# Mixed graph neural network layer with windowed edge segment sums

A Trainium2 kernel in raw Bass, and a series of changes to it. Each change is traced through the code, then its result is given.

The kernel runs 200,000 edges through in 196 chunks of 1,024 and sums messages per destination node in windows of 48 nodes. SP loads edge attributes, the Pool engine gathers table rows, ACT applies the Relu, DVE builds one-hot and weighted matrices, and PE multiplies eight tiles per chunk into one PSUM bank. DVE then adds 48-column parts of that bank to `sums` at an offset loaded from `base_row`. Of the chunks, 176 use two alternating banks `acc_ps`, and 20 early ones use `acc_e`. A degree loop runs before this and the output matmuls with normalisation run after it; counting semaphores, some started with a credit, order all engines.

## The inputs

The reference program's inputs, by name, type and shape:

~~~text
x: float32 [6250, 64]
src: int32 [200000]
dst: int32 [200000]
edge_attr_64: float32 [200000, 64]
edge_weight: float32 [200000]
L0_gnn_weights: float32 [5]
L0_gnn_Wgcn: float32 [64, 64]
L0_gnn_bgcn: float32 [64]
L0_gnn_Wsage_s: float32 [64, 64]
L0_gnn_Wsage_n: float32 [64, 64]
L0_gnn_bsage: float32 [64]
L0_gnn_gin_eps: float32 []
L0_gnn_Wgin: float32 [64, 64]
L0_gnn_bgin: float32 [64]
L0_gnn_Wgc1: float32 [64, 64]
L0_gnn_Wgc2: float32 [64, 64]
L0_gnn_bgc: float32 [64]
L0_gnn_Wedge: float32 [64, 64]
L0_gnn_bedge: float32 [64]
~~~

## The kernel

This version passes the check below. Parts that the changes do not touch are left out, as marked.

~~~python
from contextlib import ExitStack
import concourse.bass as bass
import numpy as np
from concourse import mybir
F32 = mybir.dt.float32
BF16 = mybir.dt.bfloat16
I32 = mybir.dt.int32
U32 = mybir.dt.uint32
ALU = mybir.AluOpType
ACT = mybir.ActivationFunctionType
AX = mybir.AxisListType
P = 128
N, D = 6250, 64
E = 200000
TILES = 8
CHUNK = P * TILES
CHUNKS = -(-E // CHUNK)
LAST_START = E - CHUNK
LAST_OLD = (CHUNKS - 1) * CHUNK - LAST_START
UNROLL = 4
STEPS = CHUNKS // UNROLL
EARLY = 20
LATE = CHUNKS - EARLY
LATE_STEPS = LATE // UNROLL
WINDOW = 48
WINDOWS = -(-N // WINDOW)
NT = -(-N // P)
NPAD = P * NT
SUMS = NPAD + WINDOW
TROW = D + 4
BLOCK = D + TROW
BITS = WINDOW.bit_length()
SHIFTED = NT + NT
PAD = 1 << (BITS - 1)
TURNS = 4
FAR = 1.0e6
EPS = 1e-5
GROUP = 7
assert CHUNKS == STEPS * UNROLL and EARLY % UNROLL == 0 and EARLY <= LATE_STEPS and NT >= WINDOW and NT % GROUP == 0 and 2 * PAD > WINDOW
def build(nc, x, src, dst, edge_attr, edge_weight, mix, Wgcn, bgcn, Wsage_s, Wsage_n, bsage,
          gin_eps, Wgin, bgin, Wgc1, Wgc2, bgc, Wedge, bedge, out):
    ctx = ExitStack()
    with ctx:
        def sb(name, shape, dt=F32):
            return ctx.enter_context(nc.sbuf_tensor(name, shape, dt))
        def pb(name, shape):
            return ctx.enter_context(nc.psum_tensor(name, shape, F32))
        def sem(name):
            return ctx.enter_context(nc.semaphore(name))
        table = nc.dram_tensor("node_table", [NPAD, TROW], F32, kind="Internal").ap()
        LOW, HIGH = P, CHUNKS - P
# ... lines 52 to 59 left out
        FEATS, HOTS = UNROLL * TILES * BLOCK, UNROLL * TILES * 3 * WINDOW
        ring = sb("ring", [P, FEATS + HOTS])
        feat = ring[:, 0:FEATS].rearrange("p (u j b) -> p u j b", u=UNROLL, b=BLOCK)
        hot = ring[:, FEATS:FEATS + HOTS].rearrange("p (u j k n) -> p u j k n", u=UNROLL, k=3, n=WINDOW)
        attr_flat = attr[:, :, :, :].rearrange("p u j b -> p (u j b)")
        row_far = ring[:, SUMS + 12 * D:SUMS + 12 * D + CHUNK]
        signs = ring[:, 0:TURNS * CHUNK // 2].bitcast(BF16).rearrange("p (k e) -> p k e", k=TURNS)
        row_dst = attr_flat[:, 0:2 * CHUNK].rearrange("p (g e) -> p g e", g=2)
        least = sb("least", [P, 2])
        most = sb("most", [P, 2])
        unfit = sb("unfit", [P, 2])
        unfit_any = sb("unfit_any", [P, 1])
        fits = sb("fits", [P, 1])
# ... lines 73 to 85 left out
        minus_mid = sb("minus_mid", [P, 1])
        at = SUMS + 12 * D + CHUNK
        assert FEATS <= SUMS and at + EARLY * TILES <= FEATS + HOTS
        early_idx = ring[:, at:at + EARLY * TILES].bitcast(U32).rearrange("p (c j) -> p c j", j=TILES)
        win_off = sb("win_off", [P, 1])
        zero = sb("zero", [P, 1])
        at = TURNS * CHUNK // 2
        def piece(n):
            nonlocal at
            at += n
            return ring[:, at - n:at]
        slots, cuts, row_starts = piece(WINDOW), piece(WINDOW + 1), piece(P + 2)
        at_least = piece(2 * (P + 2)).rearrange("p (g n) -> p g n", g=2)
# ... lines 99 to 119 left out
        ends = np.cumsum(sizes).tolist()
        early = sb("early", [P, ends[-1]])
        feat_e, attr_e, hot_e, high_e, low_e = (early[:, b - n:b] for b, n in zip(ends, sizes))
        feat_e, attr_e, low_e = (t.rearrange("p (j n) -> p j n", j=TILES) for t in (feat_e, attr_e, low_e))
        hot_e = hot_e.rearrange("p (j k n) -> p j k n", j=TILES, k=3)
        src_all = high_e.bitcast(I32)
        kept = early[:, 0:TURNS * CHUNK].rearrange("p (k e) -> p k e", k=TURNS)
        xT = sb("xT", [D + 1, P])
        x_tile = sb("x_tile", [P, D])
        W_in = ring[:, SUMS:SUMS + 7 * D].rearrange("p (k d) -> p k d", d=D)
        b_in = ring[0:D + 1, SUMS + 7 * D:SUMS + 12 * D].rearrange("p (k d) -> p k d", d=D)
        mix_sb = sb("mix_sb", [P, 5])
        eps_sb = sb("eps_sb", [P, 1])
# ... lines 133 to 139 left out
        h_tmp = ring[:, NT * D:(NT + 4 * GROUP) * D].rearrange("p (k t d) -> p k t d", k=4, d=D)
        squares = attr_flat[:, 0:2 * GROUP * D].rearrange("p (s t d) -> p s t d", s=2, d=D)
        mean = sb("mean", [P, NT])
        var = sb("var", [P, NT])
        psum = pb("psum", [P, 8 * 512])
        bank = [psum[:, k * 512:(k + 1) * 512] for k in range(8)]
        acc_ps, flip_ps, misc_ps, x_ps, node_ps = bank[0:2], bank[2:4], bank[4], bank[2][0:D, 0:P], bank[3][:, 0:D]
        acc_e, root_ps = bank[7], bank[4]
        w_ps = psum[:, 0:1024], psum[:, 5 * 512:7 * 512]
        deg_ps = bank[7][:, 0:2 * NT].rearrange("p (k t) -> p k t", t=NT)
        sum_ps = [psum[:, s * 2048:s * 2048 + GROUP * D].rearrange("p (t c) -> p t c", c=D) for s in range(2)]
        pair_ps = [psum[:, s * 2048 + 512:s * 2048 + 512 + GROUP * 2 * D].rearrange("p (t c) -> p t c", c=2 * D)
                   for s in range(2)]
# ... lines 153 to 159 left out
        pool_chain = sem("pool_chain")
        unfit_ready, unfit_counted = sem("unfit_ready"), sem("unfit_counted")
        base_ready, base_flipped, base_stored = sem("base_ready"), sem("base_flipped"), sem("base_stored")
        rows_ready, flipped, flip_used = sem("rows_ready"), sem("flipped"), sem("flip_used")
        dst_flip_used = sem("dst_flip_used")
        src_wrapped, w_lifted = sem("src_wrapped"), sem("w_lifted")
        cuts_set, sign_done, weight_done = sem("cuts_set"), sem("sign_done"), sem("weight_done")
        deg_chain, windows_moved = sem("deg_chain"), sem("windows_moved")
        deg_product, deg_added = sem("deg_product"), sem("deg_added")
        root_in, root_out = sem("root_in"), sem("root_out")
        table_ready, table_stored = sem("table_ready"), sem("table_stored")
        tile_taken, x_flipped, x_flip_used, ones_row = sem("tile_taken"), sem("x_flipped"), sem("x_flip_used"), sem("ones_row")
        node_product, node_taken = sem("node_product"), sem("node_taken")
# ... lines 173 to 188 left out
        centred, squared, var_ready, root_ready = sem("centred"), sem("squared"), sem("var_ready"), sem("root_ready")
        out_ready, stored = sem("out_ready"), sem("stored")
        FLIPS = 3 * 2 * (TILES // 4)
        DST_FLIPS = FLIPS // 3
        GROUPS = NT // GROUP
        ALONE = NT - LATE_STEPS
        SIGNS = 2 * (WINDOW + 1)
        def node_tile(i):
            return ALONE + i
        block = ctx.enter_context(nc.Block())
        def flip_place(t, g, n, half):
            return t[:, g * P:g * P + n, 4 * half:4 * half + 4].rearrange("p c j -> p j c")
        def flip_of(q, n):
            return flip_ps[(q - 1) % 2].rearrange("p (j c) -> p j c", j=4)[:, :, 0:n]
        def first_windows(eng, c, n):
            return nc.values_load_multi_w_load_instructions(
                base_row[0:1, bass.ds(c, n)], engines=(eng.engine,), min_val=0, max_val=N - 1,
                skip_runtime_bounds_check_because="destinations are nodes")[1]
        def window_at(first, v):
            return nc.s_assert_within(first + v * WINDOW, 0, NPAD,
                                      skip_runtime_bounds_check_because="first is 0 in all passes but the first")
        def rows_of(t, c0, c1):
            return t[c0 * CHUNK:c1 * CHUNK].rearrange("(c e) -> c e", e=CHUNK)
        def load_rows(eng, t, rows, loaded):
            eng.dma_start(rows[:, 0, :], rows_of(t, 0, P)).then_inc(loaded, 16)
            full = CHUNKS - 1 - P
            cut = full - full % 16
            eng.dma_start(rows[0:cut, 1, :], rows_of(t, P, P + cut)).then_inc(loaded, 16)
            eng.dma_start(rows[cut:full, 1, :], rows_of(t, P + cut, P + full)).then_inc(loaded, 16)
            eng.dma_start(rows[full:full + 1, 1, :],
                          t[LAST_START:E].rearrange("(a e) -> a e", a=1)).then_inc(loaded, 16)
        ROWS_LOADED = 4 * 16
        def node_rows(t, rows):
            full = N // NT
            cut = full - full % 16
            v = t[0:full * NT, :].rearrange("(p t) d -> p t d", t=NT)
            rest = N - full * NT
            return ((v[0:cut], rows[0:cut]), (v[cut:full], rows[cut:full]),
                    (t[full * NT:N, :].rearrange("(p t) d -> p t d", p=1), rows[full:full + 1, 0:rest]))
        X_LOADED = 3 * 16
        @block.sync
        def _(sp):
# ... lines 231 to 242 left out
            with sp.Fori(0, n_pass) as v:
                def load_attributes(i, u):
                    start = (i * UNROLL + u + EARLY) * CHUNK
                    if u == UNROLL - 1:
                        start = nc.s_assert_within(
                            start - (i // (LATE_STEPS - 1)) * ((CHUNKS - 1) * CHUNK - LAST_START), min_val=0,
                            max_val=LAST_START, skip_runtime_bounds_check_because="the last chunk is moved back")
                    sp.wait_ge(relu_ready, v * LATE + i * UNROLL + u + 1)
                    sp.dma_start(attr[:, u, :, :].rearrange("p j d -> p (j d)"),
                                 edge_attr[bass.ds(start, CHUNK), :].rearrange(
                                     "(p j) d -> p (j d)", p=P)).then_inc(attr_loaded[u], 16)
# ... lines 254 to 282 left out
        def _(pool):
# ... lines 284 to 315 left out
            with pool.Fori(0, n_pass) as v:
                with pool.Fori(0, LATE_STEPS) as i:
                    for u in range(UNROLL):
                        it = v * LATE + i * UNROLL + u
                        pool.wait_ge(staged, it + 1)
                        pool.wait_ge(chunk_product, it + 1)
                        pool.sem_inc(gathers_begun, 1)
                        for j in range(TILES):
# ... lines 324 to 328 left out
        def _(act):
# ... lines 330 to 338 left out
            for g, n in groups:
                nc.scalar.copy(w_ps[g][0:n], row_w[0:n, g]).then_inc(w_lifted, 1)
            q = DST_FLIPS
            for to in (e_w, e_src):
# ... lines 343 to 352 left out
            nc.scalar.copy(idx[:, :, :], e_src[:, EARLY:EARLY + UNROLL]).then_inc(staged, UNROLL)
            nc.scalar.copy(e_src[:, CHUNKS:CHUNKS + UNROLL], e_src[:, EARLY:EARLY + UNROLL]).then_inc(src_wrapped, 1)
            act.wait_ge(src_wrapped, 1)
            for t in range(ALONE):
                act.wait_ge(x_flipped, t + 1)
                if t == 0:
                    act.wait_ge(ones_row, 1)
                nc.scalar.copy(xT[0:D], x_ps).then_inc(x_flip_used, 1)
                act.wait_ge(node_product, t + 1)
                nc.scalar.copy(h_node[:, t], node_ps).then_inc(node_taken, 1)
            act.wait_ge(base_stored, 1)
            n_pass = act.value_load(passes[0:1, 0:1], min_val=1, max_val=WINDOWS)
            with act.Fori(0, n_pass) as v:
                act.wait_ge(cuts_set, v + 1)
                for n in range(WINDOW + 1):
                    for g, rows in groups:
                        k = 2 * n + g
                        if k >= TURNS:
                            act.wait_ge(sign_done, v * SIGNS + (k - TURNS + 1))
                        nc.scalar.activation(signs[0:rows, k % TURNS], row_dst[0:rows, g], ACT.Sign, bias=cuts[0:rows, n:n + 1],
                                             scale=-1.0, accum_out=signed[0:rows, g, n:n + 1]).then_inc(sign_done, 1)
            act.wait_ge(zero_ready, 1)
            nc.scalar.copy(sums[:, 0], zero[:, 0:1].to_broadcast([P, SUMS])).then_inc(sums_zeroed, 1)
            act.wait_ge(root_in, 1)
            nc.scalar.activation(deg_root[:], deg_max[:, 0], ACT.Sqrt).then_inc(root_out, 1)
            act.sem_inc(relu_ready, UNROLL)
            act.sem_inc(early_relu_ready, 1)
            act.wait_ge(consts, 8)
            act.wait_ge(early_gathered, EARLY * TILES * 16)
            with act.Fori(0, n_pass) as v:
                def late_step(i, early):
                    for u in range(UNROLL):
                        act.wait_ge(gathered[u], (v * LATE_STEPS + i + 1) * (16 * TILES))
                        nc.scalar.copy(idx[:, u], e_src[:, (i + 1) * UNROLL + u + EARLY]).then_inc(staged, 1)
                        if u == 0:
                            step = v * LATE_STEPS + i + ALONE
                            act.wait_ge(node_product, step)
                            was = nc.s_assert_within(node_tile(i - 1) + (LATE_STEPS - 1 - i) // (LATE_STEPS - 1) * LATE_STEPS, ALONE,
                                                     NT - 1, skip_runtime_bounds_check_because="the tile before, or the last one")
                            nc.scalar.copy(h_node[:, bass.ds(was, 1)].rearrange("p t d -> p (t d)"), node_ps).then_inc(node_taken, 1)
                            act.wait_ge(x_flipped, step + 1)
                            nc.scalar.copy(xT[0:D], x_ps).then_inc(x_flip_used, 1)
                            after = nc.s_assert_within(node_tile(i + 1) - i // (LATE_STEPS - 1) * LATE_STEPS, ALONE, NT - 1,
                                                       skip_runtime_bounds_check_because="the next tile, or the first one")
                            nc.scalar.copy(x_tile[:], table_sb[:, bass.ds(after, 1), 0:D].rearrange("p t d -> p (t d)")
                                           ).then_inc(tile_taken, 1)
                        act.wait_ge(summed_in, v * LATE + i * UNROLL + u + 1)
                        nc.scalar.activation(feat[:, u, :, 0:D], attr[:, u], ACT.Relu).then_inc(relu_ready, 1)
                        if early and u == 1:
                            act.wait_ge(early_summed, v * EARLY + i + 1)
                            nc.scalar.activation(feat_e[:, :, 0:D], attr_e, ACT.Relu).then_inc(early_relu_ready, 1)
                with act.Fori(0, EARLY) as i:
                    act.wait_ge(src_all_loaded, (v * EARLY + i + 1) * 16)
                    nc.scalar.activation(high_e, src_all, ACT.Square, bias=minus_mid[:]).then_inc(distance_ready, 1)
                    act.wait_ge(early_product, v * EARLY + i + 1)
                    nc.scalar.copy(feat_e[:, :, D:2 * D], early_x[:, i]).then_inc(early_copied, 1)
                    late_step(i, True)
                with act.Fori(EARLY, LATE_STEPS) as i:
                    late_step(i, False)
            act.wait_ge(node_product, n_pass * LATE_STEPS + ALONE)
            nc.scalar.copy(h_node[:, NT - 1], node_ps).then_inc(node_taken, 1)
            for g in range(GROUPS + 1):
                if g < GROUPS:
                    act.wait_ge(centred, g + 1)
                    nc.scalar.activation(squares[:, g % 2], h[:, g * GROUP:(g + 1) * GROUP], ACT.Square).then_inc(squared, 1)
                if g > 0:
                    tiles = slice((g - 1) * GROUP, g * GROUP)
# ... lines 420 to 423 left out
        def _(dve):
            chain = [0]
            def link(ins):
                chain[0] += 1
                ins.then_inc(dve_chain, 1)
                dve.wait_ge(dve_chain, chain[0])
            dve.sem_inc(added, 2 * 3)
            dve.sem_inc(early_added, 3)
            nc.vector.memset(zero[:], 0.0).then_inc(zero_ready, 1)
            nc.vector.memset(sums[:, 1], 0.0).then_inc(sums_zeroed, 1)
            nc.vector.memset(eps_ln[:], EPS)
            nc.vector.memset(xT[D:D + 1], 1.0).then_inc(ones_row, 1)
            nc.vector.memset(deg_node, 0.0)
# ... lines 437 to 453 left out
            nc.vector.scalar_tensor_tensor(out=row_dst[0:HIGH, 1], in0=raw_dst[0:HIGH, 1], scalar=base[0:HIGH, 1:2],
                                           in1=row_far[0:HIGH], op0=ALU.subtract, op1=ALU.add).then_inc(base_ready, 1)
            dve.wait_ge(base_flipped, 1)
            nc.vector.tensor_copy(base_row[:], misc_ps[0:1, P:P + CHUNKS]).then_inc(base_stored, 1)
            q = 0
            for g, n in groups:
# ... lines 460 to 468 left out
            def scaled(to, of, by):
                return nc.vector.tensor_scalar(to, of, by, None, ALU.mult)
            def plus(to, of, by):
                return nc.vector.scalar_tensor_tensor(out=to, in0=of, scalar=by, in1=to, op0=ALU.mult, op1=ALU.add)
# ... lines 473 to 489 left out
            def window(v, count):
                nc.vector.tensor_scalar(e_tmp[:], e_dst[:], win_off[:, 0:1], -1.0, ALU.subtract, ALU.max).then_inc(pass_step, 1)
                dve.wait_ge(pass_step, count + v * 3 + 1)
                nc.vector.tensor_scalar(e_win[:], e_tmp[:], float(WINDOW), None, ALU.min).then_inc(pass_step, 1)
                nc.vector.tensor_scalar(win_off[:], win_off[:], float(WINDOW), None, ALU.add).then_inc(pass_step, 1)
                dve.wait_ge(pass_step, count + v * 3 + 3)
                dve.sem_inc(windows_set, 1)
# ... lines 497 to 500 left out
            DEG_LINKS = 6 + 4 * BITS
            with dve.Fori(0, n_pass) as v:
                before = dve.snap(v * DEG_LINKS)
                links = [0]
                def then(ins):
                    links[0] += 1
                    ins.then_inc(deg_chain, 1)
                    dve.wait_ge(deg_chain, before + links[0])
# ... lines 509 to 518 left out
                    then(nc.vector.tensor_scalar(bit[:, k], rest, float(1 << k), None, ALU.is_ge))
                    then(nc.vector.scalar_tensor_tensor(out=rest, in0=bit[:, k], scalar=-float(1 << k), in1=rest,
                                                        op0=ALU.mult, op1=ALU.add))
                then(nc.vector.tensor_scalar(bit_off, bit, -1.0, 1.0, ALU.mult, ALU.add))
                for n in range(WINDOW):
                    for g, rows in groups:
                        k = 2 * n + g
                        if k >= TURNS:
                            dve.wait_ge(weight_done, v * 2 * WINDOW + (k - TURNS + 1))
                        nc.vector.scalar_tensor_tensor(
                            out=kept[0:rows, k % TURNS], in0=row_dst[0:rows, g], scalar=slots[0:rows, n:n + 1], in1=w_ps[g][0:rows],
                            op0=ALU.is_equal, op1=ALU.mult, accum_out=window_deg[0:rows, 0, g, 0, PAD + n:PAD + n + 1]
                        ).then_inc(weight_done, 1)
                dve.wait_ge(sign_done, (v + 1) * SIGNS)
                dve.wait_ge(weight_done, (v + 1) * 2 * WINDOW)
                for g, rows in groups:
                    last = nc.vector.tensor_tensor(out=window_deg[0:rows, 0, g, 1, PAD:PAD + WINDOW], in0=signed[0:rows, g, 1:],
                                                   in1=signed[0:rows, g, 0:WINDOW], op=ALU.subtract)
                then(last)
                for turn, k in enumerate(reversed(range(BITS))):
                    of, to = window_deg[:, turn % 2], window_deg[:, 1 - turn % 2]
# ... lines 540 to 546 left out
                    if k:
                        then(last)
                last.then_inc(windows_moved, 1)
                dve.wait_ge(deg_product, v + 1)
                for t in (at_node, slots, cuts):
# ... lines 552 to 554 left out
            nc.vector.tensor_scalar(deg_max[:, 0], deg_node[:, 0], 1.0, None, ALU.max)
            nc.vector.tensor_scalar(deg_max[:, 1], deg_node[:, 1], 0.5, 1.0, ALU.mult, ALU.max).then_inc(root_in, 1)
            dve.wait_ge(root_in, 1)
            link(nc.vector.reciprocal(inv_count[:], deg_max[:, 1]))
# ... lines 559 to 561 left out
            nc.vector.tensor_copy(table_sb[:, :, D:D + 1], inv_root[:, :].unsqueeze(2)).then_inc(table_ready, 1)
            dve.wait_ge(sums_zeroed, 2)
            dve.wait_ge(early_gathered, EARLY * TILES * 16)
            link(nc.vector.memset(win_off[:], 0.0))
            with dve.Fori(0, n_pass) as v:
                window(v, 0)
                def late_step(i, early):
                    firsts = first_windows(dve, EARLY + i * UNROLL, UNROLL)
                    def features(u):
                        c = i * UNROLL + u + EARLY
                        it = v * LATE + i * UNROLL + u
                        turn = v * LATE_STEPS + i + 1
                        dve.wait_ge(chunk_product, it + 1)
                        window_hots(hot[:, u], c).then_inc(hot_made, 1)
                        dve.wait_ge(hot_made, it + 1)
                        weigh(hot[:, u], 1, e_w[:, c])
                        dve.wait_ge(gathered[u], turn * (16 * TILES))
                        nc.vector.tensor_tensor(out=wroot[:, u], in0=e_w[:, c], in1=feat[:, u, :, 2 * D],
                                                op=ALU.mult).then_inc(wroot_ready, 1)
                        dve.wait_ge(attr_loaded[u], turn * 16)
                        nc.vector.tensor_tensor(out=attr[:, u], in0=attr[:, u], in1=feat[:, u, :, D:2 * D],
                                                op=ALU.add).then_inc(summed_in, 1)
                        dve.wait_ge(wroot_ready, it + 1)
                        weigh(hot[:, u], 2, wroot[:, u]).then_inc(hots_ready, 1)
                    def add(u):
                        it = v * LATE + i * UNROLL + u
                        dve.wait_ge(chunk_product, it + 1 + UNROLL)
                        if u == 0:
                            dve.wait_ge(early_added, (v * EARLY + (i if early else EARLY) + 1) * 3)
                        dve.wait_ge(added, (it + 2) * 3)
                        add_sums(acc_ps[u % 2], firsts[u], added)
                    if early:
                        dve.wait_ge(distance_ready, v * EARLY + i + 1)
                        nc.vector.tensor_scalar(high_e, high_e, (NT // 2 + 0.5) ** 2, None, ALU.is_lt).then_inc(high_ready, 1)
                    for u in range(UNROLL):
                        features(u)
                        if u:
                            add(u - 1)
                        if early and u == 1:
                            early_features(i)
                    add(UNROLL - 1)
                    if early:
                        first, = first_windows(dve, i, 1)
                        dve.wait_ge(early_product, v * EARLY + i + 2)
                        dve.wait_ge(added, (v * LATE + (i + 1) * UNROLL + 2) * 3)
                        add_sums(acc_e, first, early_added)
                def add_sums(acc, first, done):
                    to = bass.ds(window_at(first, v), WINDOW)
                    for of, k, part in ((slice(0, P), 0, 1), (slice(D, P), 1, 0), (slice(0, D), 1, 2)):
                        ps = slice(D, P) if part == 2 else of
                        nc.vector.tensor_tensor(out=sums[of, k, to], in0=sums[of, k, to],
                                                in1=acc[ps, part * WINDOW:(part + 1) * WINDOW], op=ALU.add).then_inc(done, 1)
                def window_hots(to, c):
                    return nc.vector.tensor_tensor(
                        out=to[:, :, 0], in0=e_win[:, c].unsqueeze(2).to_broadcast([P, TILES, WINDOW]),
                        in1=iota_b[:, 0:WINDOW].unsqueeze(1).to_broadcast([P, TILES, WINDOW]), op=ALU.is_equal)
                def weigh(to, k, by):
                    return nc.vector.tensor_tensor(out=to[:, :, k], in0=to[:, :, 0],
                                                   in1=by.unsqueeze(2).to_broadcast([P, TILES, WINDOW]), op=ALU.mult)
                def early_features(c):
                    n = v * EARLY + c
                    count = dve.snap(n * 5)
                    steps = [0]
                    def then(ins):
                        steps[0] += 1
                        ins.then_inc(early_chain, 1)
                        dve.wait_ge(early_chain, count + steps[0])
                    by_tile = root_ps[:, 0:TILES * (NT + 1)].rearrange("p (j n) -> p j n", j=TILES)
                    dve.wait_ge(roots_product, n + 2)
                    then(nc.vector.scalar_tensor_tensor(out=low_src[:], in0=by_tile[:, :, NT], scalar=float(-NT),
                                                        in1=e_src[:, c], op0=ALU.mult, op1=ALU.add))
                    then(nc.vector.tensor_tensor(
                        out=low_e, in0=low_src[:, :].unsqueeze(2).to_broadcast([P, TILES, NT]),
                        in1=iota_b[:, :].unsqueeze(1).to_broadcast([P, TILES, NT]), op=ALU.is_equal))
                    then(nc.vector.tensor_tensor(out=low_e, in0=by_tile[:, :, 0:NT], in1=low_e, op=ALU.mult))
                    then(nc.vector.tensor_reduce(out=root_src[:], in_=low_e, axis=AX.X, op=ALU.add))
                    dve.wait_ge(early_copied, n + 1)
                    dve.wait_ge(attr_e_loaded, (n + 1) * 16)
                    nc.vector.tensor_tensor(out=attr_e, in0=attr_e, in1=feat_e[:, :, D:2 * D],
                                            op=ALU.add).then_inc(early_summed, 1)
                    dve.wait_ge(early_product, n + 1)
                    window_hots(hot_e, c)
                    then(nc.vector.tensor_tensor(out=wroot_e[:], in0=e_w[:, c], in1=root_src[:], op=ALU.mult))
                    weigh(hot_e, 1, e_w[:, c])
                    weigh(hot_e, 2, wroot_e[:, :]).then_inc(early_hots_ready, 1)
                with dve.Fori(0, EARLY) as i:
                    late_step(i, True)
                with dve.Fori(EARLY, LATE_STEPS) as i:
                    late_step(i, False)
            def per_node(t, tiles):
                return t[:, tiles].unsqueeze(2).to_broadcast([P, GROUP, D])
            def combine(g):
                tiles, s = slice(g * GROUP, (g + 1) * GROUP), g % 2
                t0, t1 = h_tmp[:, 2 * s], h_tmp[:, 2 * s + 1]
                dve.wait_ge(out_product, g + 1)
                nc.vector.tensor_tensor(out=t0, in0=pair_ps[s][:, :, 0:D], in1=per_node(inv_root, tiles), op=ALU.mult)
                nc.vector.tensor_tensor(out=h[:, tiles], in0=sum_ps[s], in1=h_node[:, tiles], op=ALU.add)
                nc.vector.tensor_tensor(out=t1, in0=pair_ps[s][:, :, D:2 * D], in1=per_node(inv_count, tiles),
                                        op=ALU.mult).then_inc(out_taken, 1)
                dve.wait_ge(out_taken, g + 1)
                link(nc.vector.tensor_tensor(out=t0, in0=t0, in1=t1, op=ALU.add))
                link(nc.vector.tensor_tensor(out=h[:, tiles], in0=h[:, tiles], in1=t0, op=ALU.add))
                link(nc.vector.tensor_reduce(out=mean[:, tiles], in_=h[:, tiles], axis=AX.X, op=ALU.add))
                link(nc.vector.tensor_scalar(mean[:, tiles], mean[:, tiles], 1.0 / D, None, ALU.mult))
                nc.vector.tensor_tensor(out=h[:, tiles], in0=h[:, tiles], in1=per_node(mean, tiles),
                                        op=ALU.subtract).then_inc(centred, 1)
            def scale(g):
                tiles = slice(g * GROUP, (g + 1) * GROUP)
                dve.wait_ge(root_ready, g + 1)
                link(nc.vector.reciprocal(var[:, tiles], deg_root[:, tiles]))
                nc.vector.tensor_tensor(out=h[:, tiles], in0=h[:, tiles], in1=per_node(var, tiles), op=ALU.mult).then_inc(out_ready, 1)
            for g in range(GROUPS + 1):
                if g < GROUPS:
                    combine(g)
                if g > 0:
                    tiles = slice((g - 1) * GROUP, g * GROUP)
                    dve.wait_ge(squared, g)
                    nc.vector.tensor_reduce(out=var[:, tiles], in_=squares[:, (g - 1) % 2], axis=AX.X, op=ALU.add).then_inc(var_ready, 1)
                if g > 1:
                    scale(g - 2)
            scale(GROUPS - 1)
        @block.tensor
        def _(pe):
# ... lines 685 to 688 left out
            pe.wait_ge(unfit_ready, 1)
            nc.tensor.matmul(misc_ps[:, 0:1], ones[:], unfit_any[:], start=True, stop=True).then_inc(unfit_counted, 1)
            pe.wait_ge(base_ready, 1)
            for g, n in groups:
                last = nc.tensor.transpose(misc_ps[0:1, P + g * P:P + g * P + n], base[0:n, g:g + 1], ident[0:n, 0:n])
            last.then_inc(base_flipped, 1)
            q = 0
            for k, rows in enumerate((row_dst, row_w, row_src)):
                if k == 1:
                    pe.wait_ge(w_loaded, ROWS_LOADED)
                for g, n in groups:
# ... lines 700 to 702 left out
                    for half in range(TILES // 4):
# ... lines 704 to 708 left out
                        for j in range(4):
                            last = nc.tensor.transpose(flip_ps[(q - 1) % 2][:, j * P:j * P + n],
                                                       v[0:n, 4 * half + j], ident[0:n, 0:n])
                        last.then_inc(flipped, 1)
            pe.wait_ge(base_stored, 1)
            n_pass = pe.value_load(passes[0:1, 0:1], min_val=1, max_val=WINDOWS)
# ... lines 715 to 717 left out
            def flip_x(tile):
                nc.tensor.transpose(x_ps, tile, ident[:]).then_inc(x_flipped, 1)
            def node_part():
                nc.tensor.matmul(node_ps, xT[:, :], W_node[:, :], start=True, stop=True).then_inc(node_product, 1)
            for t in range(ALONE):
                flip_x(table_sb[:, t, 0:D])
# ... lines 724 to 727 left out
            with pe.Fori(0, n_pass) as v:
                pe.wait_ge(windows_moved, v + 1)
                for g, rows in groups:
                    for part in range(2):
                        last = nc.tensor.matmul(deg_ps, row_hot[0:rows, g, 1 - part:1 - part + P],
                                                window_deg[0:rows, 0, g, :, PAD + part * NT:PAD + (part + 1) * NT],
                                                start=(g, part) == (0, 0), stop=(g, part) == (1, 1))
                last.then_inc(deg_product, 1)
            with pe.Fori(0, n_pass) as v:
                def segment_sums(to, features, hots):
                    for j in range(TILES):
                        last = nc.tensor.matmul(to[:, 0:3 * WINDOW], features[:, j, 0:2 * D],
                                                hots[:, j].rearrange("p k n -> p (k n)"),
                                                start=(j == 0), stop=(j == TILES - 1))
                    return last
                def late_step(i, early):
                    step = v * LATE_STEPS + i + ALONE
                    pe.wait_ge(x_flip_used, step + 1)
                    pe.wait_ge(node_taken, step + 1)
                    pe.wait_ge(tile_taken, v * LATE_STEPS + i + 1)
                    node_part()
                    flip_x(x_tile[:])
                    if early:
                        pe.wait_ge(high_ready, v * EARLY + i + 1)
                        for j in range(TILES):
                            last = nc.tensor.matmul(root_ps[:, j * (NT + 1):(j + 1) * (NT + 1)],
                                                    high_e[:, j:CHUNK:TILES], root_part[:, :], start=True, stop=True)
                        last.then_inc(roots_product, 1)
                    for u in range(UNROLL):
                        it = v * LATE + i * UNROLL + u
                        pe.wait_ge(relu_ready, it + 1 + UNROLL)
                        pe.wait_ge(hots_ready, it + 1)
                        pe.wait_ge(added, (it + 1) * 3)
                        segment_sums(acc_ps[u % 2], feat[:, u], hot[:, u]).then_inc(chunk_product, 1)
                        if early and u == 1:
                            pe.wait_ge(early_relu_ready, v * EARLY + i + 2)
                            pe.wait_ge(early_hots_ready, v * EARLY + i + 1)
                            pe.wait_ge(early_added, (v * EARLY + i + 1) * 3)
                            segment_sums(acc_e, feat_e, hot_e).then_inc(early_product, 1)
                with pe.Fori(0, EARLY) as i:
                    late_step(i, True)
                with pe.Fori(EARLY, LATE_STEPS) as i:
                    late_step(i, False)
            pe.wait_ge(early_added, (n_pass * EARLY + 1) * 3)
            pe.wait_ge(added, (n_pass * LATE + 2) * 3)
            pe.wait_ge(node_taken, n_pass * LATE_STEPS + ALONE + 1)
            for g in range(GROUPS):
                if g >= 2:
                    pe.wait_ge(out_taken, g - 1)
                for k, to, W in ((0, sum_ps[g % 2], W_sum[:, :]), (1, pair_ps[g % 2], W_pair[:, :, :].rearrange("p a d -> p (a d)"))):
                    for n in range(GROUP):
                        t = g * GROUP + n
                        last = nc.tensor.matmul(to[:, n], sums[:, k, t:t + (P - 1) * NT + 1:NT], W, start=True, stop=True)
                last.then_inc(out_product, 1)
INPUTS = ("x", "src", "dst", "edge_attr_64", "edge_weight", "L0_gnn_weights", "L0_gnn_Wgcn", "L0_gnn_bgcn",
          "L0_gnn_Wsage_s", "L0_gnn_Wsage_n", "L0_gnn_bsage", "L0_gnn_gin_eps", "L0_gnn_Wgin", "L0_gnn_bgin",
          "L0_gnn_Wgc1", "L0_gnn_Wgc2", "L0_gnn_bgc", "L0_gnn_Wedge", "L0_gnn_bedge")
def kernel(**inputs):
# ... lines 786 to 789 left out
    for name in INPUTS:
# ... lines 791 to 794 left out
        args.append(nc.dram_tensor(f"in_{name}", a.shape, mybir.dt.from_np(a.dtype), kind="ExternalInput").ap())
    out = nc.dram_tensor("out", (N, D), F32, kind="ExternalOutput").ap()
# ... lines 797 to 799 left out
~~~

## The check

Each version is built for the chip and then run in the instruction-level simulator with its race detector on. The run must end, and the outputs must be finite and agree with the reference within bounds. A version can fail by a data race (a PSUM bank conflict among them), a semaphore race, a deadlock, NaN or inf, wrong values, a read of memory that it has not written, or a refusal by the build. The simulator fills memory that was never written with NaN and refuses most reads of bytes that still belong to an earlier tile.

## Change 1, to the kernel above

~~~diff
--- before.py
+++ after.py
@@ -18,6 +18,8 @@
 LAST_START = E - CHUNK
 LAST_OLD = (CHUNKS - 1) * CHUNK - LAST_START
 UNROLL = 4
+ACCS = 4
+LAG = 3
 STEPS = CHUNKS // UNROLL
 EARLY = 20
 LATE = CHUNKS - EARLY
@@ -36,7 +38,7 @@
 FAR = 1.0e6
 EPS = 1e-5
 GROUP = 7
-assert CHUNKS == STEPS * UNROLL and EARLY % UNROLL == 0 and EARLY <= LATE_STEPS and NT >= WINDOW and NT % GROUP == 0 and 2 * PAD > WINDOW
+assert CHUNKS == STEPS * UNROLL and EARLY % UNROLL == 0 and EARLY <= LATE_STEPS and ACCS == UNROLL > LAG and NT >= WINDOW and NT % GROUP == 0 and 2 * PAD > WINDOW
 def build(nc, x, src, dst, edge_attr, edge_weight, mix, Wgcn, bgcn, Wsage_s, Wsage_n, bsage,
           gin_eps, Wgin, bgin, Wgc1, Wgc2, bgc, Wedge, bedge, out):
     ctx = ExitStack()
@@ -143,7 +145,7 @@
         var = sb("var", [P, NT])
         psum = pb("psum", [P, 8 * 512])
         bank = [psum[:, k * 512:(k + 1) * 512] for k in range(8)]
-        acc_ps, flip_ps, misc_ps, x_ps, node_ps = bank[0:2], bank[2:4], bank[4], bank[2][0:D, 0:P], bank[3][:, 0:D]
+        acc_ps, flip_ps, misc_ps, x_ps, node_ps = bank[0:2] + bank[5:7], bank[2:4], bank[4], bank[2][0:D, 0:P], bank[3][:, 0:D]
         acc_e, root_ps = bank[7], bank[4]
         w_ps = psum[:, 0:1024], psum[:, 5 * 512:7 * 512]
         deg_ps = bank[7][:, 0:2 * NT].rearrange("p (k t) -> p k t", t=NT)
@@ -427,7 +429,7 @@
                 chain[0] += 1
                 ins.then_inc(dve_chain, 1)
                 dve.wait_ge(dve_chain, chain[0])
-            dve.sem_inc(added, 2 * 3)
+            dve.sem_inc(added, ACCS * 3)
             dve.sem_inc(early_added, 3)
             nc.vector.memset(zero[:], 0.0).then_inc(zero_ready, 1)
             nc.vector.memset(sums[:, 1], 0.0).then_inc(sums_zeroed, 1)
@@ -565,8 +567,8 @@
             link(nc.vector.memset(win_off[:], 0.0))
             with dve.Fori(0, n_pass) as v:
                 window(v, 0)
-                def late_step(i, early):
-                    firsts = first_windows(dve, EARLY + i * UNROLL, UNROLL)
+                def late_step(i, early, begun=True):
+                    firsts = first_windows(dve, EARLY - LAG + i * UNROLL, UNROLL)
                     def features(u):
                         c = i * UNROLL + u + EARLY
                         it = v * LATE + i * UNROLL + u
@@ -583,28 +585,31 @@
                                                 op=ALU.add).then_inc(summed_in, 1)
                         dve.wait_ge(wroot_ready, it + 1)
                         weigh(hot[:, u], 2, wroot[:, u]).then_inc(hots_ready, 1)
-                    def add(u):
-                        it = v * LATE + i * UNROLL + u
-                        dve.wait_ge(chunk_product, it + 1 + UNROLL)
-                        if u == 0:
-                            dve.wait_ge(early_added, (v * EARLY + (i if early else EARLY) + 1) * 3)
-                        dve.wait_ge(added, (it + 2) * 3)
-                        add_sums(acc_ps[u % 2], firsts[u], added)
                     if early:
                         dve.wait_ge(distance_ready, v * EARLY + i + 1)
                         nc.vector.tensor_scalar(high_e, high_e, (NT // 2 + 0.5) ** 2, None, ALU.is_lt).then_inc(high_ready, 1)
                     for u in range(UNROLL):
                         features(u)
-                        if u:
-                            add(u - 1)
+                        if u == 2 and early and begun:
+                            dve.wait_ge(early_added, (v * EARLY + i + 1) * 3)
+                        elif u == 0 and not early:
+                            dve.wait_ge(early_added, (v * EARLY + EARLY + 1) * 3)
+                        if begun or u == LAG:
+                            add(i * UNROLL + u - LAG, u - LAG, firsts[u])
                         if early and u == 1:
+                            if begun:
+                                add_early(i - 1, i * UNROLL - 1)
                             early_features(i)
-                    add(UNROLL - 1)
-                    if early:
-                        first, = first_windows(dve, i, 1)
-                        dve.wait_ge(early_product, v * EARLY + i + 2)
-                        dve.wait_ge(added, (v * LATE + (i + 1) * UNROLL + 2) * 3)
-                        add_sums(acc_e, first, early_added)
+                def add(c, turn, first):
+                    it = v * LATE + c
+                    dve.wait_ge(chunk_product, it + 1 + UNROLL)
+                    dve.wait_ge(added, (it + ACCS) * 3)
+                    add_sums(acc_ps[turn % ACCS], first, added)
+                def add_early(c, late_adds):
+                    first, = first_windows(dve, c, 1)
+                    dve.wait_ge(early_product, v * EARLY + c + 2)
+                    dve.wait_ge(added, (v * LATE + late_adds + ACCS) * 3)
+                    add_sums(acc_e, first, early_added)
                 def add_sums(acc, first, done):
                     to = bass.ds(window_at(first, v), WINDOW)
                     for of, k, part in ((slice(0, P), 0, 1), (slice(D, P), 1, 0), (slice(0, D), 1, 2)):
@@ -644,10 +649,15 @@
                     then(nc.vector.tensor_tensor(out=wroot_e[:], in0=e_w[:, c], in1=root_src[:], op=ALU.mult))
                     weigh(hot_e, 1, e_w[:, c])
                     weigh(hot_e, 2, wroot_e[:, :]).then_inc(early_hots_ready, 1)
-                with dve.Fori(0, EARLY) as i:
+                late_step(0, True, begun=False)
+                with dve.Fori(1, EARLY) as i:
                     late_step(i, True)
+                add_early(EARLY - 1, EARLY * UNROLL - LAG)
                 with dve.Fori(EARLY, LATE_STEPS) as i:
                     late_step(i, False)
+                firsts = first_windows(dve, CHUNKS - LAG, LAG)
+                for k in range(LAG):
+                    add(LATE - LAG + k, k - LAG, firsts[k])
             def per_node(t, tiles):
                 return t[:, tiles].unsqueeze(2).to_broadcast([P, GROUP, D])
             def combine(g):
@@ -758,7 +768,7 @@
                         pe.wait_ge(relu_ready, it + 1 + UNROLL)
                         pe.wait_ge(hots_ready, it + 1)
                         pe.wait_ge(added, (it + 1) * 3)
-                        segment_sums(acc_ps[u % 2], feat[:, u], hot[:, u]).then_inc(chunk_product, 1)
+                        segment_sums(acc_ps[u], feat[:, u], hot[:, u]).then_inc(chunk_product, 1)
                         if early and u == 1:
                             pe.wait_ge(early_relu_ready, v * EARLY + i + 2)
                             pe.wait_ge(early_hots_ready, v * EARLY + i + 1)
@@ -769,7 +779,7 @@
                 with pe.Fori(EARLY, LATE_STEPS) as i:
                     late_step(i, False)
             pe.wait_ge(early_added, (n_pass * EARLY + 1) * 3)
-            pe.wait_ge(added, (n_pass * LATE + 2) * 3)
+            pe.wait_ge(added, (n_pass * LATE + ACCS) * 3)
             pe.wait_ge(node_taken, n_pass * LATE_STEPS + ALONE + 1)
             for g in range(GROUPS):
                 if g >= 2:
~~~

The change widens `acc_ps` from two PSUM banks to four, adding `bank[5:7]`, and makes the vector engine add each chunk's product three chunks late, draining the remainder after the loops. Two things are to be checked: whether the `added` and `early_added` counts order every read-modify-write of `sums` and every bank reuse, and whether `w_ps` and `pair_ps` are never live in banks 5 and 6 alongside `acc_ps`.

`added` starts at `ACCS * 3` = 12, and each late `add_sums` raises it by 3. `add` waits for `(it + ACCS) * 3`, which is all `it` earlier adds, so each late add reads `sums` after the previous write. In step i the early add follows chunk 4i-2, and `i * UNROLL - 1` counts the adds up to there. The next late add waits for `(v * EARLY + i + 1) * 3`, which includes that early add. The last early add waits for 80 - 3 = 77 adds, chunks 0 to 76.

PE's `(it + 1) * 3` means chunk `it - 4` is added, the last user of `acc_ps[u]`; DVE does that add before the hots of `it`. `turn % ACCS` gives 1, 2, 3, 0 for chunks 4i-3 to 4i, the banks PE wrote.

`w_ps[1]` is banks 5 and 6. DVE passes its `weight_done` waits before it raises the first `hots_ready`, so its reads precede `segment_sums`. `pair_ps[1]` is written after `(n_pass * LATE + ACCS) * 3`, which includes the three drained adds.

Verdict: it passes the check.

Result: the version passed the check.

## Change 2, to the kernel above

This one passes the check and is taken as given; a later change starts from it.

~~~diff
--- before.py
+++ after.py
@@ -89,7 +89,7 @@
         early_idx = ring[:, at:at + EARLY * TILES].bitcast(U32).rearrange("p (c j) -> p c j", j=TILES)
         win_off = sb("win_off", [P, 1])
         zero = sb("zero", [P, 1])
-        at = TURNS * CHUNK // 2
+        at = 2 * CHUNK
         def piece(n):
             nonlocal at
             at += n
~~~

## Change 3, on top of change 1

~~~diff
--- before.py
+++ after.py
@@ -768,7 +768,7 @@
                         pe.wait_ge(relu_ready, it + 1 + UNROLL)
                         pe.wait_ge(hots_ready, it + 1)
                         pe.wait_ge(added, (it + 1) * 3)
-                        segment_sums(acc_ps[u], feat[:, u], hot[:, u]).then_inc(chunk_product, 1)
+                        segment_sums(acc_ps[u % 2], feat[:, u], hot[:, u]).then_inc(chunk_product, 1)
                         if early and u == 1:
                             pe.wait_ge(early_relu_ready, v * EARLY + i + 2)
                             pe.wait_ge(early_hots_ready, v * EARLY + i + 1)
@@ -779,7 +779,7 @@
                 with pe.Fori(EARLY, LATE_STEPS) as i:
                     late_step(i, False)
             pe.wait_ge(early_added, (n_pass * EARLY + 1) * 3)
-            pe.wait_ge(added, (n_pass * LATE + ACCS) * 3)
+            pe.wait_ge(added, (n_pass * LATE + 2) * 3)
             pe.wait_ge(node_taken, n_pass * LATE_STEPS + ALONE + 1)
             for g in range(GROUPS):
                 if g >= 2:
~~~

The change makes `segment_sums` write `acc_ps[u % 2]` while `add` still reads `acc_ps[turn % ACCS]`, and lowers the tensor engine's last wait on `added` to `(n_pass * LATE + 2) * 3`. Two things are to be checked: whether each `add` reads the bank holding its own chunk's product before that bank is rewritten, and whether the last wait covers every `add_sums` into `sums` before the output matmuls.

Before chunk 2 of the first step PE waits for `added` at `(it + 1) * 3` = 9, and the credit is already 12, so no add has to happen. Its `segment_sums` goes to `acc_ps[2 % 2]`, bank 0, which holds chunk 0's product. The `hots_ready` it needs is raised at the end of `features(2)`. DVE adds chunk 0 only after `features(3)`, at `u == LAG`, and waits there for chunk 0's own product and nothing later.

So PE writes bank 0 and DVE reads it on the same partitions with nothing between them. The Trainium skill's PSUM page says the hardware does not arbitrate this and raises an error; if the matmuls finish first, chunk 0's product is gone. For chunks 2 and 3 `add` reads banks 5 and 6, which `segment_sums` no longer writes, but those adds come a step later.

With the credit of 12, `(n_pass * LATE + 2) * 3` asks for all adds but two. The last two drained adds may still be changing `sums` when the output matmuls read it. That second fault lies behind every loop, so bank 0 is met first.

Verdict: it fails with a data race.

Result: the version failed with a data race.

~~~text
PsumBankConflict: PSUM bank conflict (core 0): DVE READ(psum) and the earlier PE WRITE(psum) both use PSUM bank 0, partitions 0-31, and nothing orders them: the earlier instruction is PE instruction #108 and engine DVE is only synchronized with PE instructions through #84. Two engines may not access one 2048-byte PSUM bank within the same 32-partition quadrant at the same time, reads included and whether or not their bytes overlap (here partitions 0-127 on PE and 0-127 on DVE): the bank is one single-ported RAM per partition and the hardware does not arbitrate. On trn2 the NEFF runs to completion and NRT reports TRAINIUM_NC_ERROR_TYPE_PSUM_COLLISION (NRT_EXEC_COMPLETED_WITH_ERR, code 1004), a colliding read can return corrupted data and a colliding Activation or DVE write is mostly dropped; measured for every pairing of a PE write, an Activation read or write and a DVE read or write in one block, clean across quadrants and across banks. Order the two with a semaphore wait, or put them on different banks. (neuron-cc's scheduler fences such pairs, in a pass concourse does not run; Tile serializes the accesses to each PSUM bank.)
[cut]
~~~

## Change 4, on top of change 2

~~~diff
--- before.py
+++ after.py
@@ -32,7 +32,6 @@
 BITS = WINDOW.bit_length()
 SHIFTED = NT + NT
 PAD = 1 << (BITS - 1)
-TURNS = 4
 FAR = 1.0e6
 EPS = 1e-5
 GROUP = 7
@@ -63,7 +62,8 @@
         hot = ring[:, FEATS:FEATS + HOTS].rearrange("p (u j k n) -> p u j k n", u=UNROLL, k=3, n=WINDOW)
         attr_flat = attr[:, :, :, :].rearrange("p u j b -> p (u j b)")
         row_far = ring[:, SUMS + 12 * D:SUMS + 12 * D + CHUNK]
-        signs = ring[:, 0:TURNS * CHUNK // 2].bitcast(BF16).rearrange("p (k e) -> p k e", k=TURNS)
+        kept = ring[:, 0:CHUNK]
+        signs = ring[:, CHUNK:2 * CHUNK]
         row_dst = attr_flat[:, 0:2 * CHUNK].rearrange("p (g e) -> p g e", g=2)
         least = sb("least", [P, 2])
         most = sb("most", [P, 2])
@@ -123,7 +123,6 @@
         feat_e, attr_e, low_e = (t.rearrange("p (j n) -> p j n", j=TILES) for t in (feat_e, attr_e, low_e))
         hot_e = hot_e.rearrange("p (j k n) -> p j k n", j=TILES, k=3)
         src_all = high_e.bitcast(I32)
-        kept = early[:, 0:TURNS * CHUNK].rearrange("p (k e) -> p k e", k=TURNS)
         xT = sb("xT", [D + 1, P])
         x_tile = sb("x_tile", [P, D])
         W_in = ring[:, SUMS:SUMS + 7 * D].rearrange("p (k d) -> p k d", d=D)
@@ -163,7 +162,7 @@
         rows_ready, flipped, flip_used = sem("rows_ready"), sem("flipped"), sem("flip_used")
         dst_flip_used = sem("dst_flip_used")
         src_wrapped, w_lifted = sem("src_wrapped"), sem("w_lifted")
-        cuts_set, sign_done, weight_done = sem("cuts_set"), sem("sign_done"), sem("weight_done")
+        cuts_set, signs_summed = sem("cuts_set"), sem("signs_summed")
         deg_chain, windows_moved = sem("deg_chain"), sem("windows_moved")
         deg_product, deg_added = sem("deg_product"), sem("deg_added")
         root_in, root_out = sem("root_in"), sem("root_out")
@@ -192,7 +191,6 @@
         DST_FLIPS = FLIPS // 3
         GROUPS = NT // GROUP
         ALONE = NT - LATE_STEPS
-        SIGNS = 2 * (WINDOW + 1)
         def node_tile(i):
             return ALONE + i
         block = ctx.enter_context(nc.Block())
@@ -366,11 +364,9 @@
                 act.wait_ge(cuts_set, v + 1)
                 for n in range(WINDOW + 1):
                     for g, rows in groups:
-                        k = 2 * n + g
-                        if k >= TURNS:
-                            act.wait_ge(sign_done, v * SIGNS + (k - TURNS + 1))
-                        nc.scalar.activation(signs[0:rows, k % TURNS], row_dst[0:rows, g], ACT.Sign, bias=cuts[0:rows, n:n + 1],
-                                             scale=-1.0, accum_out=signed[0:rows, g, n:n + 1]).then_inc(sign_done, 1)
+                        last = nc.scalar.activation(signs[0:rows], row_dst[0:rows, g], ACT.Sign, bias=cuts[0:rows, n:n + 1],
+                                                    scale=-1.0, accum_out=signed[0:rows, g, n:n + 1])
+                last.then_inc(signs_summed, 1)
             act.wait_ge(zero_ready, 1)
             nc.scalar.copy(sums[:, 0], zero[:, 0:1].to_broadcast([P, SUMS])).then_inc(sums_zeroed, 1)
             act.wait_ge(root_in, 1)
@@ -522,15 +518,10 @@
                 then(nc.vector.tensor_scalar(bit_off, bit, -1.0, 1.0, ALU.mult, ALU.add))
                 for n in range(WINDOW):
                     for g, rows in groups:
-                        k = 2 * n + g
-                        if k >= TURNS:
-                            dve.wait_ge(weight_done, v * 2 * WINDOW + (k - TURNS + 1))
-                        nc.vector.scalar_tensor_tensor(
-                            out=kept[0:rows, k % TURNS], in0=row_dst[0:rows, g], scalar=slots[0:rows, n:n + 1], in1=w_ps[g][0:rows],
-                            op0=ALU.is_equal, op1=ALU.mult, accum_out=window_deg[0:rows, 0, g, 0, PAD + n:PAD + n + 1]
-                        ).then_inc(weight_done, 1)
-                dve.wait_ge(sign_done, (v + 1) * SIGNS)
-                dve.wait_ge(weight_done, (v + 1) * 2 * WINDOW)
+                        last = nc.vector.scalar_tensor_tensor(
+                            out=kept[0:rows], in0=row_dst[0:rows, g], scalar=slots[0:rows, n:n + 1], in1=w_ps[g][0:rows],
+                            op0=ALU.is_equal, op1=ALU.mult, accum_out=window_deg[0:rows, 0, g, 0, PAD + n:PAD + n + 1])
+                dve.wait_ge(signs_summed, v + 1)
                 for g, rows in groups:
                     last = nc.vector.tensor_tensor(out=window_deg[0:rows, 0, g, 1, PAD:PAD + WINDOW], in0=signed[0:rows, g, 1:],
                                                    in1=signed[0:rows, g, 0:WINDOW], op=ALU.subtract)
~~~

The change replaces the four-turn `kept` and `signs` buffers with single float32 slices of `ring`, and replaces the per-instruction `sign_done` and `weight_done` semaphores with one `signs_summed` increment per pass. Two things are to be checked: whether successive same-engine writes to `kept` and to `signs` need no wait between them, and whether every accumulated column of `signed` and `window_deg` has landed before it is read.

Each pass writes `kept` 2 * 48 = 96 times on DVE and `signs` 2 * 49 = 98 times on ACT. In the version it starts from, each write of a pass after the first four waited for the instruction four turns back. Now every DVE write goes to `ring[:, 0:CHUNK]`, raises no semaphore, and has no wait before the next. At slot 0 the first group writes 128 rows and the second then writes rows 0 to 67 of the same 1,024 columns. Nothing orders the second write behind the first one's completion, and the check fails there.

`signs` has the same gap, but ACT's loop stands behind its five `ALONE` round trips with PE. No printed line reads `kept`, so on a chip the order of these writes should not matter; what is broken is the check's rule.

For the sums, `signs_summed` is raised by the last of ACT's 98 activations, and that queue is strict FIFO like DVE's, so `signed` is complete. The `window_deg` columns are covered by `then(last)`, which waits on a DVE instruction queued behind all 96. That place holds.

Verdict: it fails with a data race.

Result: the version failed with a data race.

~~~text
RaceCondition: Single-core race (core 0)
WRITE(ring) without proper synchronization with prior op WRITE(ring) which is DVE instruction #63, but this WRITE is only synchronized with DVE instructions through #62.
Prior Instruction I-1555 : DVE TensorScalarPtr wait:S[deg_chain]>=R[DVE_tmp_1552] out=[dt.float32@ring_set:[[8832, 128], [1, 1024]], dt.float32@ring_set+2955:[[8832, 128], [1, 1]]] in=[dt.float32@attr_set:[[2048, 128], [1, 1024]], dt.float32@ring_set+2048:[[8832, 128], [1, 1]], dt.float32@psum_set:[[4096, 128], [1, 1024]]] op0=AluOpType.is_equal reverse0=False op1=AluOpType.mult reverse1=False apply_transpose=False is_tensor_scalar_addr=False is_scalar_tensor_tensor=True is_tensor_tensor_scan=False negate_second_output=False 
[cut]
~~~
